# A change to a kernel

A Trainium2 kernel in Tile. Each change is traced through the code before it is run; then its result is given, and at the end why.

## The inputs

The reference program's inputs, by name, type and shape:

~~~text
x: float32 [4, 512, 512]
itok_BxS_13_99985: int32 [4, 512]
ctx_2048: float32 [4, 512, 512]
L0_ffn_norm_w: float32 [512]
L0_ffn_gate_w: float32 [32, 512]
L0_ffn_w13: float32 [32, 512, 512]
L0_ffn_w2: float32 [32, 256, 512]
L0_ffn_shared_gate_w: float32 [512, 256]
L0_ffn_shared_up_w: float32 [512, 256]
L0_ffn_shared_down_w: float32 [256, 512]
~~~

## The kernel

This version passes the check below. Parts that the changes do not touch are left out, as marked.

~~~python
import math
from contextlib import ExitStack, nullcontext
import concourse.bass as bass
import concourse.tile as tile
from concourse import mybir
from concourse.masks import make_identity, make_upper_triangular
from concourse._compat import with_exitstack
F32 = mybir.dt.float32
I32 = mybir.dt.int32
U32 = mybir.dt.uint32
AF = mybir.ActivationFunctionType
ALU = mybir.AluOpType
AX = mybir.AxisListType
PSUM = bass.MemoryType.PSUM
DRAM = bass.MemoryType.DRAM
P = 128
T = 2048
D = 512
DC = D // P
GT = 4
G = T // (GT * P)
EX = 4
NT = T // P
XB = NT + EX - 1
E = 32
K = 4
C = 512
CM = 256
MJ = CM // P
I = 256
IC = I // P
XA, XWA = 8, 64
XZ, XWB = 20, 32
XPA, XPB = P // XWA, P // XWB
NXA = XA // XPA
NX = NXA + (XZ - XA) // XPB
SL = CM + XWA
NS = E * SL
RW = D + 2 * K + 1
FAR = 20000.0
PAD = P
F16 = mybir.dt.float16
TOKENS_PER_EXPERT = 25000 // EX
LN_EPS = 1e-5
RMS_EPS = 1e-6
EXP_ZERO = -87.33654
# ... lines 47 to 61 left out
):
    nc = tc.nc
    const = ctx.enter_context(tc.tile_pool(name="const", bufs=1))
    dram = ctx.enter_context(tc.tile_pool(name="dram", bufs=1, space=DRAM))
    keep = ctx.enter_context(tc.tile_pool(name="keep", bufs=1))
    small = ctx.enter_context(tc.tile_pool(name="small", bufs=2))
    ps_t = ctx.enter_context(tc.tile_pool(name="ps_t", bufs=2, space=PSUM))
    ps_m = ctx.enter_context(tc.tile_pool(name="ps_m", bufs=3, space=PSUM))
    ps_o = ctx.enter_context(tc.tile_pool(name="ps_o", bufs=2, space=PSUM))
    ps_s = ctx.enter_context(tc.tile_pool(name="ps_s", bufs=1, space=PSUM))
    second = ctx.enter_context(ExitStack())
    mid = second.enter_context(tc.tile_pool(name="mid", bufs=2, side="right"))
    cols = second.enter_context(tc.tile_pool(name="cols", bufs=2, side="right"))
    first = ctx.enter_context(ExitStack())
    ctx_pool = first.enter_context(tc.tile_pool(name="ctx", bufs=1))
    xpool = first.enter_context(tc.tile_pool(name="xpool", bufs=2))
    h_dram = dram.tile([T, RW], F32, name="h_dram")
    s_dram = dram.tile([NS + P, RW], F32, name="s_dram")
    eo_last = dram.tile([E, D], F32, name="eo_last")
    tok_sb = const.tile([P, NT], I32, name="tok_sb")
    nc.sync.dma_start(tok_sb, tok)
    acc = keep.tile([P, NT, D], F32, name="acc")
    cT = ctx_pool.tile([P, EX, DC, D], F32, name="cT")
    for e in range(EX):
        nc.scalar.dma_start(cT[:, e], ctxT[e].rearrange("(c p) f -> p c f", p=P))
    gate_sb = const.tile([P, DC, E], F32, name="gate_sb")
    nc.scalar.dma_start(gate_sb, gateT.rearrange("(c p) e -> p c e", p=P))
    nw = const.tile([P, DC], F32, name="nw")
    nc.scalar.dma_start(nw, norm_w)
    shw13 = keep.tile([P, DC, 2 * I], F32, name="shw13")
    nc.scalar.dma_start(shw13[:, :, :I], sh_gate.rearrange("(c p) f -> p c f", p=P))
    nc.scalar.dma_start(shw13[:, :, I:], sh_up.rearrange("(c p) f -> p c f", p=P))
    shw2 = keep.tile([P, IC, D], F32, name="shw2")
    nc.scalar.dma_start(shw2, sh_down.rearrange("(c p) d -> p c d", p=P))
    def const_iota(shape, pattern, name, base=0, channel=0):
        t = const.tile(shape, F32, name=name)
        nc.gpsimd.iota(t, pattern, base=base, channel_multiplier=channel, allow_small_or_imprecise_dtypes=True)
        return t
    iota_q = const_iota([P, P], [[1, P]], "iota_q")
    tri = const.tile([P, P], F32, name="tri")
    make_upper_triangular(nc, tri, val=1.0, diag=False)
    tok1 = const_iota([P, NT], [[1, NT]], "tok1", base=1, channel=NT)
    ident = const.tile([P, P], F32, name="ident")
    ones = const.tile([P, P], F32, name="ones")
    nc.vector.memset(ones, 1.0)
    mhalf = const.tile([P, 2, GT], F32, name="mhalf")
    nc.vector.memset(mhalf, -0.5)
    iota_e = const_iota([P, E], [[1, E]], "iota_e")
    row_b = const_iota([P, XB], [[P, XB]], "row_b", channel=1)
    spare = const_iota([P, 1], [[0, 1]], "spare", base=NS, channel=1)
    spare_n = const_iota([P, 1], [[0, 1]], "spare_n", base=-NS - 1, channel=-1)
    ones16 = const.tile([P, P], F16, name="ones16")
    nc.vector.memset(ones16, 1.0)
    tri16 = const.tile([P, P], F16, name="tri16")
    nc.vector.tensor_copy(tri16, tri)
    make_identity(nc, ident)
    stack = const.tile([P, E], F32, name="stack")
    nc.vector.tensor_reduce(stack, ident.rearrange("p (c e) -> p e c", e=E), AX.X, ALU.add)
    minus = const.tile([P, 2], F32, name="minus")
    nc.vector.memset(minus, -1.0)
    euler = const.tile([P, GT, K], F32, name="euler")
    nc.vector.memset(euler, math.e)
    def rank_rows():
        rank_x = const_iota([P, NX], [[XPA, NX]], "rank_x")
        nc.gpsimd.iota(
            rank_x[:, NXA:], [[XPB, NX - NXA]], base=XA, channel_multiplier=0, allow_small_or_imprecise_dtypes=True
        )
        part = const.tile([P, 2], F32, name="part")
# ... lines 130 to 137 left out
        nc.vector.tensor_scalar(rank_x[:, NXA:], rank_x[:, NXA:], part[:, 1:2], None, ALU.add)
        return rank_x
    def split(s, pool, name):
        shape = list(s.shape)
        si = pool.tile(shape, I32, tag="si", name="si")
        nc.vector.tensor_copy(si, s)
        both = []
        for op, by, n in ((ALU.arith_shift_right, 7, "blk"), (ALU.bitwise_and, P - 1, "row")):
            vi = pool.tile(shape, I32, tag="vi" + n, name="vi")
            nc.vector.tensor_single_scalar(vi, si, by, op)
            v = pool.tile(shape, F32, tag=n, name=f"{n}_{name}")
            nc.vector.tensor_copy(v, vi)
            both.append(v)
        return both
    def sums(src, shape, axis, n, pool, name):
        a = src
        by = 1
        while by < n:
            b = pool.tile(shape, F32, tag=f"sum{by % 3}", name=f"{name}{by}")
# ... lines 157 to 165 left out
    def behind(ins, other, kind=mybir.DependencyClass.NoSync):
        tc.add_manual_dep(
            ins.ins,
            other.ins.name,
            mybir.DependencyInfo(kind, mybir.DependencyReason.DATA),
            reason="order",
        )
    def apart(ins, others, reason):
        for o in others:
            tc.declare_no_dep(ins.ins, o.ins, reason=reason)
    ge = ctx_pool.tile([P, EX + 1, NT], F32, name="ge")
# ... lines 177 to 180 left out
    xm = ctx_pool.tile([P, EX, NT], F32, name="xm")
    nc.vector.tensor_tensor(xm, ge[:, :EX, :], ge[:, 1:, :], ALU.subtract)
    xcum = sums(xm, [P, EX, NT], 2, NT, ctx_pool, "xcum")
    px = ps_s.tile([P, 2, EX], F32, tag="sm", name="px")
    for n, m in enumerate((ones, tri)):
        nc.tensor.matmul(px[:, n, :], m, xcum[:, :, NT - 1], start=True, stop=True)
    xs_ = ctx_pool.tile([P, EX + 1], F32, name="xs_")
# ... lines 188 to 190 left out
    xo = ctx_pool.tile([P, EX], F32, name="xo")
    nc.vector.scalar_tensor_tensor(xo, px[:, 1, :], -1.0, xs_[:, :EX], ALU.add, ALU.add)
    xv = ctx_pool.tile([P, EX, NT], F32, name="xv")
    nc.vector.tensor_tensor(xv, xcum, xo.unsqueeze(2).to_broadcast([P, EX, NT]), ALU.add)
    nc.vector.tensor_tensor(xv, xv, xm, ALU.mult)
    xrow = const.tile([P, NT], F32, name="xrow")
    nc.vector.tensor_reduce(xrow, xv.rearrange("p e t -> p t e"), AX.X, ALU.add)
    xblk, xq = split(xrow, ctx_pool, "x")
    xa = ctx_pool.tile([P, NT, P], F16, name="xa")
    xbt = ctx_pool.tile([P, NT, NT], F32, name="xbt")
    xb16 = ctx_pool.tile([P, NT, NT], F16, name="xb16")
# ... lines 202 to 208 left out
    pi = ps_s.tile([P, NT], F32, tag="sm", name="pi")
# ... lines 210 to 212 left out
    xtok = const.tile([P, NT], I32, name="xtok")
    nc.vector.tensor_scalar(xtok, pi, -1.0, None, ALU.add)
    ends = ctx_pool.tile([P, 2 * EX], F32, name="ends")
# ... lines 216 to 218 left out
    xn = ctx_pool.tile([P, EX], F32, name="xn")
    nc.vector.tensor_tensor(xn, xs_[:, 1:], xs_[:, :EX], ALU.subtract)
    some = ctx_pool.tile([P, EX], F32, name="some")
    nc.vector.tensor_scalar(some, xn, 0.0, None, ALU.is_gt)
    cum = ctx_pool.tile([P, EX + 1], F32, name="cum")
# ... lines 224 to 228 left out
    shift = ctx_pool.tile([P, EX], F32, name="shift")
    nc.vector.tensor_tensor(shift, cum[:, :EX], fl[:, :EX], ALU.subtract)
    step = ctx_pool.tile([P, 3, EX - 1], F32, name="step")
# ... lines 232 to 235 left out
    xb = ctx_pool.tile([P, XB, EX - 1], F32, name="xb")
# ... lines 237 to 242 left out
    be = ctx_pool.tile([P, XB], F32, name="be")
    nc.vector.tensor_reduce(be, xb, AX.X, ALU.add)
    be_i = ctx_pool.tile([P, XB], I32, name="be_i")
    nc.vector.tensor_copy(be_i, be)
    of = ctx_pool.tile([P, 3, XB], F32, name="of")
    xbs = ctx_pool.tile([P, 3, XB, EX - 1], F32, name="xbs")
# ... lines 249 to 255 left out
    xw = ctx_pool.tile([P, XB], F32, name="xw")
    nc.vector.tensor_tensor(xw, of[:, 0, :], row_b, ALU.add)
    valid = ctx_pool.tile([P, XB], F32, name="valid")
# ... lines 259 to 262 left out
    bl_i = ctx_pool.tile([P, XB], I32, name="bl_i")
    nc.vector.tensor_copy(bl_i, xw)
    nc.vector.tensor_single_scalar(bl_i, bl_i, 7, ALU.arith_shift_right)
    xmv = ctx_pool.tile([P, NT, 2], F32, name="xmv")
    xr = ctx_pool.tile([P, NT], F32, name="xr")
    loads, roots, powers, reads, adds_x, fronts = [], [], [], [], [], []
    on_pool = []
    def in_turn(ins):
        if on_pool:
            behind(ins, on_pool[-1])
        on_pool.append(ins)
    def x_block(j):
        ins = nc.gpsimd.indirect_dma_start(
            out=acc[:, j, :],
            out_offset=None,
            in_=x,
            in_offset=bass.IndirectOffsetOnAxis(ap=xtok[:, j : j + 1], axis=0),
        )
        apart(ins, reads + adds_x, "of blocks before")
        loads.append(ins)
        in_turn(ins)
    def x_moments(j):
        st = small.tile([P, nc.vector.BN_STATS_DIM], F32, tag="st", name=f"st_a{j}")
        ins = nc.vector.bn_stats(st, acc[:, j, :])
        nc.vector.bn_aggr(xmv[:, j, :], st)
        return ins
    def x_root(j, n=1):
        js = slice(j, j + n)
        ve = small.tile([P, GT], F32, tag="ve", name="ve")
        nc.vector.tensor_scalar(ve[:, :n], xmv[:, js, 1], LN_EPS, None, ALU.add)
        ins = nc.gpsimd.tensor_tensor(xr[:, js], ve[:, :n], mhalf[:, 0, :n], ALU.pow)
        apart(ins, powers, "of blocks before")
        roots.extend([ins] * n)
        in_turn(ins)
    def queued(after_):
        return tc.issue_after(after_.ins) if after_ is not None else nullcontext()
    downs, ups_ = [], []
    off = {}
    hn_, xT_, aT_, ups, act, made = {}, {}, {}, {}, {}, {}
    def x_norm(b):
        with queued(downs[-1] if downs else None):
            off[b] = nc.tensor.value_load(be_i[0:1, b : b + 1], min_val=0, max_val=EX - 1)
        with queued(adds_x[-1] if adds_x else None):
            dv = nc.vector.value_load(bl_i[0:1, b : b + 1], min_val=0, max_val=NT - 1)
        with queued(reads[-1] if reads else None):
            ac = nc.scalar.value_load(bl_i[0:1, b : b + 1], min_val=0, max_val=NT - 1)
        rv = xpool.tile([P, 2], F32, tag="rv", name="rv", bufs=3)
        ins = nc.vector.tensor_tensor(rv[:, 0:1], xr[:, bass.ds(dv, 1)], valid[:, b : b + 1], ALU.mult)
        apart(ins, [q for q in roots[b + 1 :] if q not in roots[: b + 1]], "of blocks that come later")
        powers.append(ins)
        nc.vector.scalar_tensor_tensor(
            rv[:, 1:2], xmv[:, bass.ds(dv, 1), 0], -1.0, rv[:, 0:1], ALU.mult, ALU.mult
        )
        hn_[b] = xpool.tile([P, D], F32, tag="hn", name="hn")
        ins = nc.scalar.activation(
            hn_[b],
            acc[:, bass.ds(ac, 1), :].rearrange("p o d -> p (o d)"),
            AF.Identity,
            bias=rv[:, 1:2],
            scale=rv[:, 0:1],
        )
        apart(ins, fronts, "of blocks that are done")
        apart(ins, loads[b + 1 :], "of blocks that come later")
        reads.append(ins)
    def turn_block(src, tag, name, eng):
        tp = ps_t.tile([P, DC, P], F32, tag="tp", name="tp")
        for c in range(DC):
            nc.tensor.transpose(tp[:, c, :], src[:, c * P : (c + 1) * P], ident)
        t = xpool.tile([P, DC, P], F32, tag=tag, name=name)
        if eng is nc.scalar:
            nc.scalar.copy(t, tp)
        else:
            nc.vector.tensor_copy(t, tp)
        return t
    def up(b, cs):
        if cs[0] == 0:
            ups[b] = ps_m.tile([P, D], F32, tag="mm", name="pp")
        for c in cs:
            ins = nc.tensor.matmul(
                ups[b],
                xT_[b][:, c, :],
                cT[:, bass.ds(off[b], 1), c, :].rearrange("p o f -> p (o f)"),
                start=(c == 0),
                stop=(c == DC - 1),
            )
        ups_.append(ins)
    def gate(b):
        s = xpool.tile([P, D], F32, tag="s", name="s")
        nc.scalar.activation(s, ups[b], AF.Silu)
        act[b] = xpool.tile([P, D], F32, tag="a", name="a")
        made[b] = nc.vector.tensor_tensor(act[b], s, ups[b], ALU.mult)
    def down(b):
        po = ps_o.tile([P, D], F32, tag="po", name="po")
        for f in range(DC):
            ins = nc.tensor.matmul(
                po,
                aT_[b][:, f, :],
# ... lines 360 to 362 left out
            )
        downs.append(ins)
        with queued(made[b]):
            dv = nc.vector.value_load(bl_i[0:1, b : b + 1], min_val=0, max_val=NT - 1)
        row = acc[:, bass.ds(dv, 1), :].rearrange("p o d -> p (o d)")
        ins = nc.vector.tensor_tensor(row, row, po, ALU.add)
# ... lines 369 to 371 left out
    def xattn():
        def fetched(*js):
            for j in js:
                x_block(j)
        fetched(0, 1)
        for b in range(2):
            x_moments(b)
            x_root(b)
            x_norm(b)
            fetched(2 + b)
        xT_[0] = turn_block(hn_[0], "xT", "xT", nc.vector)
        up(0, range(DC))
        gate(0)
        xT_[1] = turn_block(hn_[1], "xT", "xT", nc.vector)
        for b in range(2, GT):
            x_moments(b)
            x_root(b)
            fetched(*range(GT + 6 * (b - 2), GT + 6 * (b - 1)))
        x_norm(2)
        for b in range(XB):
            if b % 2 == 0 and GT + 2 * b < NT:
                for j in range(GT + 2 * b, GT + 2 * b + GT):
                    st = x_moments(j)
                blanks(b // 2, st)
                x_root(GT + 2 * b, GT)
            if b + 3 < XB:
                x_norm(b + 3)
            if b + 1 < XB:
                up(b + 1, range(DC // 2))
            aT_[b] = turn_block(act[b], "aT", "aT", nc.scalar)
            if b + 1 < XB:
                up(b + 1, range(DC // 2, DC))
                gate(b + 1)
            n = b - (XB - NT) - 2
            if n >= 0:
                turn_row(n, ups_[-1])
            if b + 2 < XB:
                xT_[b + 2] = turn_block(hn_[b + 2], "xT", "xT", nc.vector)
            if n >= 0 and n % GT == GT - 1:
                route(n // GT)
            down(b)
            j = b - (XB - NT)
            if j >= 1:
                norm(j - 1)
            if j >= 0:
                settle(j)
            if j >= GT + 4:
                scatter(j - GT - 4)
            for late_, what in ((2, choose), (3, spread), (4, number)):
                if j >= late_ and (j - late_) % GT == GT - 1:
                    what((j - late_) // GT)
    hs, h2T, tops = {}, {}, {}
    row_puts, out_puts, out_puts_l = [], [], []
    slot = const.tile([P, NT, K], I32, name="slot")
    before_ = [const.tile([P, E], F16, name=f"before{g}") for g in range(G + 1)]
    nc.vector.memset(before_[0], 0.0)
    mv2 = cols.tile([P, NT, 2], F32, name="mv2", bufs=1)
    rs = cols.tile([P, NT, 2], F32, name="rs", bufs=1)
    nb = cols.tile([P, NT, 2], F32, name="nb", bufs=1)
    r1 = cols.tile([P, NT], F32, name="r1", bufs=1)
    def settle(j):
        st = small.tile([P, nc.vector.BN_STATS_DIM], F32, tag="st", name=f"st_b{j}")
        nc.vector.bn_stats(st, acc[:, j, :])
        nc.vector.bn_aggr(mv2[:, j, :], st)
        v = mv2[:, j, 1:2]
        nc.vector.tensor_scalar(rs[:, j, 0:1], v, LN_EPS, None, ALU.add)
        nc.vector.scalar_tensor_tensor(rs[:, j, 1:2], rs[:, j, 0:1], RMS_EPS, v, ALU.mult, ALU.add)
        in_turn(nc.gpsimd.tensor_tensor(rs[:, j, :], rs[:, j, :], mhalf[:, 0, :2], ALU.pow))
    def norm(j):
        g, i = j // GT, j % GT
        if i == 0:
            hs[g] = cols.tile([P, GT, RW], F32, tag="h", name=f"h{g}", bufs=3)
        nc.vector.scalar_tensor_tensor(nb[:, j, :], rs[:, j, :], mv2[:, j, 0:1], minus, ALU.mult, ALU.mult)
        nc.vector.tensor_scalar(r1[:, j : j + 1], rs[:, j, 0:1], 1.0, None, ALU.add)
        for dst_, n, scale in ((hs[g][:, i, :D], 1, rs[:, j, 1:2]), (acc[:, j, :], 0, r1[:, j : j + 1])):
            ins = nc.scalar.activation(dst_, acc[:, j, :], AF.Identity, bias=nb[:, j, n : n + 1], scale=scale)
            apart(ins, adds_x[j + XB - NT + 1 :] + reads[j + XB - NT + 1 :], "of blocks that come later")
            fronts.append(ins)
    def turn_row(j, after_):
        g, i = j // GT, j % GT
        if i == 0:
            h2T[g] = cols.tile([P, DC, GT * P], F32, tag="h2T", name=f"h2T{g}", bufs=G)
        tp = ps_t.tile([P, DC, P], F32, tag="tp", name="tp")
        for c in range(DC):
            behind(nc.tensor.transpose(tp[:, c, :], hs[g][:, i, c * P : (c + 1) * P], ident), after_)
        rows = slice(i * P, (i + 1) * P)
        n = DC // 2
        nc.vector.tensor_tensor(
            h2T[g][:, :n, rows], tp[:, :n, :], nw[:, :n].unsqueeze(2).to_broadcast([P, n, P]), ALU.mult
        )
        for c in range(n, DC):
            nc.scalar.mul(h2T[g][:, c, rows], tp[:, c, :], nw[:, c : c + 1])
    def put_rows(table, index, src, puts, group):
        put = nc.gpsimd.indirect_dma_start(
            out=table,
            out_offset=bass.IndirectOffsetOnAxis(ap=index, axis=0),
            in_=src,
            in_offset=None,
        )
        if puts:
            tc.declare_no_dep(put.ins, group=group, reason="they write different rows")
        tc.add_to_no_dep_group(group, put.ins)
        puts.append(put)
        return put
    def route(g):
        pc = ps_t.tile([P, GT * P], F32, tag="tp", name="pc")
        for c in range(DC):
            nc.tensor.matmul(pc[c * E : (c + 1) * E, :], gate_sb[:, c, :], h2T[g][:, c, :], start=True, stop=True)
        lT = tops[g] = mid.tile([P, GT * P], F32, tag="silu", name=f"lT{g}")
        nc.scalar.copy(lT, pc)
    def choose(g):
        lT = tops[g]
        pl = ps_s.tile([P, GT, E], F32, tag="sm", name="pl")
        for i in range(GT):
            nc.tensor.matmul(pl[:, i, :], lT[:, i * P : (i + 1) * P], stack, start=True, stop=True)
        lg = mid.tile([P, GT, E], F32, tag="lg", name=f"lg{g}")
        nc.vector.tensor_copy(lg, pl)
        mx = mid.tile([P, GT], F32, tag="mx", name=f"mx{g}")
        nc.vector.tensor_reduce(mx, lg, AX.X, ALU.max)
        nc.vector.tensor_tensor(lg, lg, mx.unsqueeze(2).to_broadcast([P, GT, E]), ALU.subtract)
        nc.vector.tensor_scalar(lg, lg, EXP_ZERO, None, ALU.max)
        top = mid.tile([P, GT, 8], F32, tag="top", name=f"top{g}")
        idx = mid.tile([P, GT, 8], U32, tag="idx", name=f"idx{g}")
        for i in range(GT):
            nc.vector.max(top[:, i, :], lg[:, i, :])
            nc.vector.max_index(idx[:, i, :], top[:, i, :], lg[:, i, :])
        ex = mid.tile([P, GT, K], F32, tag="ex", name=f"ex{g}")
        nc.vector.memset(ex[:, :, 0:1], 1.0)
        nc.gpsimd.tensor_tensor(ex[:, :, 1:], euler[:, :, 1:], top[:, :, 1:K], ALU.pow)
        tops[g] = idx, ex
    def spread(g):
        h = hs[g]
        idx, ex = tops[g]
        ef = h[:, :, D : D + K]
        ins = nc.vector.tensor_copy(ef, idx[:, :, 0:K])
        if g < G - 1:
            behind(ins, adds_x[-1])
        oh = mid.tile([P, GT, K, E], F32, tag="oh", name=f"oh{g}")
        nc.vector.tensor_tensor(
            oh,
            iota_e.unsqueeze(1).unsqueeze(1).to_broadcast([P, GT, K, E]),
            ef.unsqueeze(3).to_broadcast([P, GT, K, E]),
            ALU.is_equal,
        )
        mask = mid.tile([P, GT, E], F32, tag="mask", name=f"mask{g}")
        nc.vector.tensor_reduce(mask, oh.rearrange("p i k e -> p i e k"), AX.X, ALU.add)
        for i in range(1, GT):
            nc.vector.tensor_tensor(mask[:, i, :], mask[:, i, :], mask[:, i - 1, :], ALU.add)
        own = mid.tile([P, E], F16, tag="own", name=f"own{g}")
        nc.vector.tensor_copy(own, mask[:, GT - 1, :])
        nc.vector.tensor_tensor(before_[g + 1], before_[g], own, ALU.add)
        pn = ps_s.tile([P, E], F32, tag="sm", name="pn")
        for m, src, first_ in ((ones16, before_[g], True), (tri16, own, False)):
            behind(nc.tensor.matmul(pn, m, src, start=first_, stop=not first_), downs[-1])
        tops[g] = oh, mask, pn, ex
    def number(g):
        oh, upto, pn, ex = tops[g]
        h = hs[g]
        ins = nc.vector.tensor_tensor(upto, upto, pn.unsqueeze(1).to_broadcast([P, GT, E]), ALU.add)
        if g < G - 1:
            behind(ins, adds_x[-1])
        nc.vector.tensor_tensor(oh, oh, upto.unsqueeze(2).to_broadcast([P, GT, K, E]), ALU.mult)
        at = mid.tile([P, GT, K], F32, tag="at", name=f"at{g}")
        nc.vector.tensor_reduce(at, oh, AX.X, ALU.add)
        has = mid.tile([P, GT, K], F32, tag="has", name=f"has{g}")
        nc.vector.tensor_scalar(has, at, float(SL), None, ALU.is_le)
        nc.vector.scalar_tensor_tensor(at, hs[g][:, :, D : D + K], float(SL), at, ALU.mult, ALU.add)
        nc.vector.scalar_tensor_tensor(at, at, spare_n, has, ALU.add, ALU.mult)
        nc.vector.tensor_scalar(slot[:, g * GT : (g + 1) * GT, :], at, spare, None, ALU.add)
        sm = mid.tile([P, GT], F32, tag="smx", name=f"smx{g}")
        nc.vector.tensor_reduce(sm, ex, AX.X, ALU.add)
        nc.vector.reciprocal(sm, sm)
        nc.vector.tensor_tensor(
            h[:, :, D + K : D + 2 * K], ex, sm.unsqueeze(2).to_broadcast([P, GT, K]), ALU.mult
        )
        nc.vector.tensor_copy(h[:, :, RW - 1], xtok[:, g * GT : (g + 1) * GT])
        nc.sync.dma_start(
            h_dram[g * GT * P : (g + 1) * GT * P, :].rearrange("(i p) w -> p i w", p=P), h
        )
    def scatter(j):
        g, i = j // GT, j % GT
        for k in range(K):
            behind(put_rows(s_dram, slot[:, j, k : k + 1], hs[g][:, i, :], row_puts, "rows"), on_pool[-1])
    def ranks():
        pn = ps_s.tile([P, E], F32, tag="sm", name="pn")
        nc.tensor.matmul(pn, ones16, before_[G], start=True, stop=True)
        n_e = slots.tile([P, E], F32, name="n_e")
        nc.vector.tensor_copy(n_e, pn)
        key = slots.tile([P, E], F32, name="key")
        nc.vector.scalar_tensor_tensor(key, n_e, float(E), iota_e, ALU.mult, ALU.subtract)
        grid = slots.tile([P, E, E], F32, tag="grid", name="grid")
        nc.vector.tensor_tensor(
            grid,
            key.unsqueeze(1).to_broadcast([P, E, E]),
            key.unsqueeze(2).to_broadcast([P, E, E]),
            ALU.is_gt,
        )
        rank = slots.tile([P, E], F32, name="rank")
        nc.vector.tensor_reduce(rank, grid, AX.X, ALU.add)
        def of(ranks_, n, name):
            pick = grid[:, :n, :]
            nc.vector.tensor_tensor(
                pick,
                ranks_.unsqueeze(2).to_broadcast([P, n, E]),
                rank.unsqueeze(1).to_broadcast([P, n, E]),
                ALU.is_equal,
            )
            nc.vector.tensor_tensor(pick, pick, iota_e.unsqueeze(1).to_broadcast([P, n, E]), ALU.mult)
            er = const.tile([P, n], F32, name=name)
            nc.vector.tensor_reduce(er, pick, AX.X, ALU.add)
            return er
        er = of(iota_e, E, "er")
        er_i = const.tile([P, E], I32, name="er_i")
        nc.vector.tensor_copy(er_i, er)
        er_x = of(rank_x, NX, "er_x")
        lim = slots.tile([P, E], F32, name="lim")
        more = slots.tile([P, E], F32, name="more")
# ... lines 589 to 592 left out
        over = slots.tile([P, 1], F32, name="over")
        nc.vector.tensor_reduce(over, lim, AX.X, ALU.add)
        over_i = const.tile([P, 1], I32, name="over_i")
        nc.vector.tensor_copy(over_i, over)
        return er, er_x, er_i, over_i
    def glu_up(xT, w13t, name):
        aT = cols.tile([P, IC, GT * P], F32, tag="aT", name=f"aT_{name}")
        for f in range(IC):
            pg = ps_m.tile([P, GT * P], F32, tag="mm", name="pg")
            pu = ps_m.tile([P, GT * P], F32, tag="mm", name="pu")
            for ps, fo in ((pg, f), (pu, IC + f)):
                for c in range(DC):
                    ins = nc.tensor.matmul(
                        ps, w13t[:, c, fo * P : (fo + 1) * P], xT[:, c, :], start=(c == 0), stop=(c == DC - 1)
                    )
            if f == 0:
                first_half = ins
            s = mid.tile([P, GT * P], F32, tag="silu", name="s")
            nc.scalar.activation(s, pg, AF.Silu)
            nc.vector.tensor_tensor(aT[:, f, :], s, pu, ALU.mult)
        return aT, first_half
    def glu_down(aT, w2t, i):
        po = ps_o.tile([P, D], F32, tag="po", name="po")
        for f in range(IC):
            nc.tensor.matmul(po, aT[:, f, i * P : (i + 1) * P], w2t[:, f, :], start=(f == 0), stop=(f == IC - 1))
        return po
    def shared(g, aT):
        for i in range(GT):
            j = g * GT + i
            po = glu_down(aT, shw2, i)
            nc.vector.tensor_tensor(acc[:, j, :], acc[:, j, :], po, ALU.add)
            put_rows(out, xtok[:, j : j + 1], acc[:, j, :], out_puts, "base")
    none = xpool.tile([P, RW], F32, name="none", bufs=1)
    nc.gpsimd.memset(none, 0.0)
    nc.sync.dma_start(out[T:, :], none[:, :D])
    nc.gpsimd.iota(none[:, RW - 1 :], [[0, 1]], base=T, channel_multiplier=1, allow_small_or_imprecise_dtypes=True)
    def blanks(n, after_):
        m = -(-NS // P // (NT // GT - 1))
        n0, n1 = n * m, min((n + 1) * m, NS // P)
        ins = nc.sync.dma_start(
            s_dram[n0 * P : n1 * P, :].rearrange("(n p) w -> p n w", p=P),
            none.unsqueeze(1).to_broadcast([P, n1 - n0, RW]),
        )
        behind(ins, after_, mybir.DependencyClass.Sync)
    xattn()
    aT_s = {}
    aT_s[0], up_s = glu_up(h2T[0], shw13, "s0")
    rank_x = rank_rows()
    norm(NT - 1)
    turn_row(NT - 2, downs[-1])
    turn_row(NT - 1, up_s)
    route(G - 1)
    choose(G - 1)
    spread(G - 1)
    number(G - 1)
    for j in range(NT - GT - 4, NT):
        scatter(j)
    first.close()
    late = ctx.enter_context(tc.tile_pool(name="late", bufs=2))
    wts_a = ctx.enter_context(tc.tile_pool(name="wts_a", bufs=2))
    third = ctx.enter_context(ExitStack())
    slots = third.enter_context(tc.tile_pool(name="slots", bufs=1))
# ... lines 655 to 659 left out
    def weights(r, e=None):
        wts = wts_a if r % 6 < 2 else wts_b
        if e is None:
            e = expert(r)
        a = wts.tile([P, DC, 2 * I], F32, tag="w13", name=f"w13_{r}")
        load(a, w13[bass.ds(e, 1)].rearrange("o (c p) f -> p (o c) f", p=P))
        b = wts.tile([P, IC, D], F32, tag="w2", name=f"w2_{r}")
        load(b, w2[bass.ds(e, 1)].rearrange("o (c p) d -> p (o c) d", p=P))
        return a, b
    s_rows = s_dram[:NS, :].rearrange("(e s) w -> e s w", s=SL)
    on_sync = []
    def load(*args):
        on_sync.append(nc.sync.dma_start(*args))
    def expert(r):
        with queued(on_sync[-4] if len(on_sync) >= 4 else None):
            return nc.sync.value_load(er_i[0:1, r : r + 1], min_val=0, max_val=E - 1)
    def fetch(r):
        xg = late.tile([P, MJ, RW], F32, tag="xg", name=f"xg_{r}", bufs=AHEAD + 1)
        load(xg, s_rows[bass.ds(expert(r), 1), :CM, :].rearrange("o (j p) w -> p (o j) w", p=P))
        return xg
    def fetch_x(rs_, name):
        m = P // len(rs_)
        xg = last.tile([P, 1, RW], F32, tag="xg_x", name=f"xg_{name}", bufs=2)
        num = last.tile([P, XPB], F32, tag="num_x", name=f"num_{name}", bufs=2)
        for i, r in enumerate(rs_):
            rows = s_rows[bass.ds(expert(r), 1), CM : CM + m, :].rearrange("o s w -> (o s) w")
            load(xg[i * m : (i + 1) * m, 0, :], rows)
            load(num[:m, i : i + 1], rows[:, RW - 1 :])
        to = last.tile([P, XPB], I32, tag="to_x", name=f"to_{name}", bufs=3)
        nc.vector.tensor_copy(to[:m, : len(rs_)], num[:m, : len(rs_)])
        return xg, to
    def tokens_of(xg, name):
        to = last.tile([P, MJ], I32, tag="to", name=f"to_{name}", bufs=4)
        nc.vector.tensor_copy(to, xg[:, :, RW - 1])
        return to
    def given(xg, e, name, last_=None):
        n = xg.shape[1]
        ws = last.tile([P, n, K], F32, tag=f"ws{n}", name=f"ws_{name}", bufs=2)
        ins = nc.vector.scalar_tensor_tensor(
            ws, xg[:, :, D : D + K], e, xg[:, :, D + K : D + 2 * K], ALU.is_equal, ALU.mult
        )
        if last_ is not None:
            behind(ins, last_)
        wt = last.tile([P, n], F32, tag=f"wt{n}", name=f"wt_{name}", bufs=3)
        nc.vector.tensor_reduce(wt, ws, AX.X, ALU.add)
        return wt
    def turn(xg, name):
        n = xg.shape[1] * P
        xT = (late if n > P else last).tile([P, DC, n], F32, tag=f"xT{n}", name=f"xT_{name}", bufs=2)
        h = 2 if n > P else DC
        for c0 in range(0, DC, h):
            tp = ps_t.tile([P, h, n], F32, tag="tp", name="tp")
            for c in range(h):
                for i in range(n // P):
                    nc.tensor.transpose(
                        tp[:, c, i * P : (i + 1) * P], xg[:, i, (c0 + c) * P : (c0 + c + 1) * P], ident
                    )
            if c0 == 0:
                nc.vector.tensor_tensor(
                    xT[:, c0 : c0 + h, :], tp, nw[:, c0 : c0 + h].unsqueeze(2).to_broadcast([P, h, n]), ALU.mult
                )
            else:
                for c in range(h):
                    nc.scalar.mul(xT[:, c0 + c, :], tp[:, c, :], nw[:, c0 + c : c0 + c + 1])
        return xT
    adds = {}
    def weighted(po, wt, name, tag):
        eo = last.tile([P, D], F32, tag=tag, name=f"eo_{name}", bufs=4 if tag == "eo" else 2)
        nc.scalar.mul(eo, po, wt)
        return eo
    def push(eo, dst, group=None):
        put = nc.gpsimd.indirect_dma_start(
            out=out,
            out_offset=bass.IndirectOffsetOnAxis(ap=dst, axis=0),
            in_=eo,
            in_offset=None,
            compute_op=ALU.add,
        )
        if group is not None:
            if group in adds:
                tc.declare_no_dep(put.ins, group=group, reason="of one expert: other rows")
            tc.add_to_no_dep_group(group, put.ins)
            adds[group] = put
    def up_rank(xT, w13t, name):
        pg = ps_m.tile([P, IC, CM], F32, tag="mm", name="pg")
        pu = ps_m.tile([P, IC, CM], F32, tag="mm", name="pu")
        for ps, f0 in ((pg, 0), (pu, IC)):
            for f in range(IC):
                for c in range(DC):
                    nc.tensor.matmul(
                        ps[:, f, :],
                        w13t[:, c, (f0 + f) * P : (f0 + f + 1) * P],
                        xT[:, c, :],
                        start=(c == 0),
                        stop=(c == DC - 1),
                    )
        s = last.tile([P, IC, CM], F32, tag="silu", name="s", bufs=2)
        nc.scalar.activation(s, pg, AF.Silu)
        aT = last.tile([P, IC, CM], F32, tag="aTm", name=f"aT_{name}", bufs=2)
        return aT, nc.vector.tensor_tensor(aT, s, pu, ALU.mult)
    def down_rank(aT, w2t, wt, to, r):
        for j in range(MJ):
            po = ps_o.tile([P, D], F32, tag="po", name="po")
            for f in range(IC):
                nc.tensor.matmul(po, aT[:, f, j * P : (j + 1) * P], w2t[:, f, :], start=(f == 0), stop=(f == IC - 1))
            eo = weighted(po, wt[:, j : j + 1], f"{r}_{j}", "eo")
            push(eo, to[:, j : j + 1], f"rank{r}")
    def up_block(xT, ws, name):
        m = P // len(ws)
        pp = ps_m.tile([P, 2 * I], F32, tag="mm", name="pp_x")
        for c in range(DC):
            for i, (w13t, _) in enumerate(ws):
                rr = slice(i * m, (i + 1) * m)
                nc.tensor.matmul(pp[rr, :], xT[:, c, rr], w13t[:, c, :], start=(c == 0), stop=(c == DC - 1))
        s = last.tile([P, I], F32, tag="silu_x", name="s_x", bufs=1)
        nc.scalar.activation(s, pp[:, :I], AF.Silu)
        a = last.tile([P, I], F32, tag="a_x", name=f"a_{name}", bufs=1)
        nc.vector.tensor_tensor(a, s, pp[:, I:], ALU.mult)
        return a
    def turn_block_act(a, name):
        tp = ps_t.tile([P, IC, P], F32, tag="tp", name="tp_x")
        for f in range(IC):
            nc.tensor.transpose(tp[:, f, :], a[:, f * P : (f + 1) * P], ident)
        aT = last.tile([P, IC, P], F32, tag="aTx", name=f"aT_{name}", bufs=1)
        nc.vector.tensor_copy(aT, tp)
        return aT
    def down_block(aT, ws):
        m = P // len(ws)
        po = ps_o.tile([P, D], F32, tag="po", name="po")
        for f in range(IC):
            for i, (_, w2t) in enumerate(ws):
                rr = slice(i * m, (i + 1) * m)
                nc.tensor.matmul(po[rr, :], aT[:, f, rr], w2t[:, f, :], start=(f == 0), stop=(f == IC - 1))
        return po
    after = {}
    for n in range(NX):
        if n < NXA:
            rs_ = range(n * XPA, (n + 1) * XPA)
        else:
            rs_ = range(XA + (n - NXA) * XPB, XA + (n - NXA + 1) * XPB)
        after[rs_[-1]] = (n, rs_)
    AHEAD = 3
    got = {0: fetch(0)}
    wt = [weights(0)]
    got[1] = fetch(1)
    wt.append(weights(1))
    third.close()
    second.close()
    wts_b = ctx.enter_context(tc.tile_pool(name="wts_b", bufs=4))
    last = ctx.enter_context(tc.tile_pool(name="last", bufs=1))
    for r in range(2, AHEAD):
        got[r] = fetch(r)
    xT = turn(got[0], "0")
    pend = None
    parts = []
    for r in range(E):
        if r + AHEAD < E:
            got[r + AHEAD] = fetch(r + AHEAD)
        if r + 2 < E:
            wt.append(weights(r + 2))
        if r in after:
            n_, rs_ = after[r]
            xgx, to_x = fetch_x(rs_, f"x{n_}")
        aT, made = up_rank(xT, wt[r][0], f"r{r}")
        wr = given(got[r], er[:, r : r + 1], f"{r}", made)
        to = tokens_of(got[r], f"{r}")
        if pend:
            n, ws, a, xw, tox = pend
            aTx = turn_block_act(a, f"x{n}")
        if r in after:
            xTx = turn(xgx, f"x{n_}")
            xw_ = given(xgx, er_x[:, n_ : n_ + 1], f"x{n_}", made)
        if r + 1 < E:
            xT = turn(got[r + 1], f"{r + 1}")
        if pend:
            eo = weighted(down_block(aTx, ws), xw[:, 0:1], f"x{n}", "eo_x")
            m = P // len(ws)
            parts += [(eo[i * m : (i + 1) * m, :], tox[:m, i : i + 1]) for i in range(len(ws))]
            pend = None
        down_rank(aT, wt[r][1], wr, to, r)
        if parts:
            push(*parts.pop(0))
        if r in after:
            ws = [wt[q] for q in rs_]
            pend = (n_, ws, up_block(xTx, ws, f"x{n_}"), xw_, to_x)
    for part_ in parts:
        push(*part_)
    slots = ctx.enter_context(tc.tile_pool(name="slots_l", bufs=1))
    need = nc.values_load(over_i[0:1, 0:1], min_val=0, max_val=E)
    with tc.If(need > 0):
        for j in range(NT):
            put_rows(out, xtok[:, j : j + 1], acc[:, j, :], out_puts_l, "base again")
        xrow_i = slots.tile([P, NT], I32, name="xrow_i")
        nc.vector.tensor_copy(xrow_i, xrow)
        ids = slots.tile([P, NT, K], F32, name="ids")
        lost = slots.tile([P, NT, K], F32, name="lost")
        upto = slots.tile([P, NT, E], F32, name="upto")
        def masked(q):
            oh = slots.tile([P, GT, K, E], F32, tag="oh", name=f"oh_l{q}", bufs=2)
            nc.vector.tensor_tensor(
                oh,
                iota_e.unsqueeze(1).unsqueeze(1).to_broadcast([P, GT, K, E]),
                ids[:, q * GT : (q + 1) * GT, :].unsqueeze(3).to_broadcast([P, GT, K, E]),
                ALU.is_equal,
            )
            return oh
        def gathered(table, index, width, tag, name):
            rows = last.tile([P, 1, width], F32, tag=tag, name=name, bufs=2 if tag == "xg_x" else 4)
            nc.gpsimd.indirect_dma_start(
                out=rows[:, 0, :],
                out_offset=None,
                in_=table,
                in_offset=bass.IndirectOffsetOnAxis(ap=index, axis=0),
            )
            return rows
        for t in range(NT):
            rows = gathered(h_dram, xrow_i[:, t : t + 1], RW, "xg_x", f"h_l{t}")
            nc.vector.tensor_copy(ids[:, t, :], rows[:, 0, D : D + K])
            nc.vector.tensor_copy(lost[:, t, :], rows[:, 0, D + K : D + 2 * K])
        for q in range(NT // GT):
            nc.vector.tensor_reduce(
                upto[:, q * GT : (q + 1) * GT, :], masked(q).rearrange("p i k e -> p i e k"), AX.X, ALU.add
            )
        for t in range(1, NT):
            nc.vector.tensor_tensor(upto[:, t, :], upto[:, t, :], upto[:, t - 1, :], ALU.add)
        pn = ps_s.tile([P, E], F32, tag="sm", name="pn_l")
        nc.tensor.matmul(pn, tri, upto[:, NT - 1, :], start=True, stop=True)
        nc.vector.tensor_tensor(upto, upto, pn.unsqueeze(1).to_broadcast([P, NT, E]), ALU.add)
        at = slots.tile([P, NT, K], F32, name="at_l")
        for q in range(NT // GT):
# ... lines 890 to 892 left out
        past = slots.tile([P, NT, K], F32, name="past")
# ... lines 894 to 900 left out
        iota_b = slots.tile([P, n], F32, name="iota_b")
        nc.gpsimd.iota(iota_b, [[1, n]], base=0, channel_multiplier=0, allow_small_or_imprecise_dtypes=True)
        tok1 = slots.tile([P, NT], F32, name="tok1_l")
        nc.gpsimd.iota(tok1, [[1, NT]], base=1, channel_multiplier=NT, allow_small_or_imprecise_dtypes=True)
        xrow1 = slots.tile([P, NT], F32, name="xrow1")
        nc.vector.tensor_scalar(xrow1, xrow, 1.0, None, ALU.add)
        nums = []
        for which, val in (("row", xrow1), ("tok", tok1)):
            pt = ps_s.tile([P, n], F32, tag="sm", name="pt")
            for t in range(NT):
                a = slots.tile([P, K, P], F16, tag="a_one", name="a_one")
                b = slots.tile([P, K, n], F16, tag="b_one", name="b_one")
# ... lines 913 to 921 left out
            num = slots.tile([P, n], F32, name=f"num_{which}")
            nc.vector.tensor_copy(num, pt)
            nums.append(num)
        src = slots.tile([P, n], I32, name="src_l")
        nc.vector.tensor_scalar(src, nums[0], -1.0, 0.0, ALU.add, ALU.max)
        pad = slots.tile([P, n], F32, name="pad_l")
        nc.vector.tensor_scalar(pad, nums[1], 0.0, None, ALU.is_equal)
        pad_row = slots.tile([P, 1], F32, name="pad_row")
        nc.vector.tensor_scalar(pad_row, row_b[:, 0:1], float(T + 1), None, ALU.add)
        nc.vector.scalar_tensor_tensor(pad, pad, pad_row, nums[1], ALU.mult, ALU.add)
        dst = slots.tile([P, n], I32, name="dst_l")
        nc.vector.tensor_scalar(dst, pad, -1.0, None, ALU.add)
        NL = C // P
        for e in range(E):
            w = weights(e, e)
            for b in range(e * NL, (e + 1) * NL):
# ... lines 938 to 941 left out
                if b % NL == NL - 1:
                    tail = last.tile([P, D], F32, tag="eo", name=f"last{e}", bufs=4)
# ... lines 944 to 946 left out
        ids_i = slots.tile([P, NT, K], I32, name="ids_i")
        nc.vector.tensor_copy(ids_i, ids)
        out_i = out[:T, :].rearrange("(p i) d -> p i d", i=NT)
        for t in range(NT):
            o = last.tile([P, D], F32, tag="eo", name=f"o{t}", bufs=4)
# ... lines 952 to 956 left out
def kernel(**inputs):
# ... lines 958 to 960 left out
    def given(name):
        return np.asarray(inputs[name])
# ... lines 963 to 978 left out
    args = [
        nc.dram_tensor(n, a.shape, mybir.dt.from_np(a.dtype), kind="ExternalInput").ap() for n, a in arrays.items()
    ]
    out = nc.dram_tensor("out", (T + PAD, D), F32, kind="ExternalOutput").ap()
# ... lines 983 to 987 left out
~~~

## The check

Each version is built for the chip and then run in the instruction-level simulator with its race detector on. The run must end, and the outputs must be finite and agree with the reference within bounds. A version can fail by a data race, a semaphore race, a deadlock, NaN or inf, wrong values, a read of memory that it has not written, or a refusal by the build. The simulator fills memory that was never written with NaN and refuses most reads of bytes that still belong to an earlier tile. Tile gives a tile its slot at its first write; tiles of one tag take their slots in the order in which the code first writes them, while other ready work may be reordered; a deadlock over slots is found when the kernel is built. The race detector takes semaphore waits and drains, with what follows from them, as order. Queue order serves between TensorE's matmuls and transposes, except in the row-tile case below; on another engine it does not order a compute instruction's write after an earlier compute instruction's read, whatever the distance. It also counts as data races, when nothing orders them, two engines on one PSUM bank and 32-partition quadrant, reads included; two matmuls from different row tiles of one tiling mode into one bank and quadrant; and two Pool instructions in which different Q7 cores both read or both write the same 16 partitions, the cores being counted from each operand's start partition. A wait on an engine's compute instruction covers its earlier compute instructions. Most reads of SBUF or PSUM bytes last written under another tensor's name are refused, padding included.

## Change 1, to the kernel above

~~~diff
--- before.py
+++ after.py
@@ -38,7 +38,7 @@
 NS = E * SL
 RW = D + 2 * K + 1
 FAR = 20000.0
-PAD = P
+PAD = 2 * P
 F16 = mybir.dt.float16
 TOKENS_PER_EXPERT = 25000 // EX
 LN_EPS = 1e-5
@@ -76,7 +76,7 @@
     ctx_pool = first.enter_context(tc.tile_pool(name="ctx", bufs=1))
     xpool = first.enter_context(tc.tile_pool(name="xpool", bufs=2))
     h_dram = dram.tile([T, RW], F32, name="h_dram")
-    s_dram = dram.tile([NS + P, RW], F32, name="s_dram")
+    s_dram = dram.tile([NS + T * K, RW], F32, name="s_dram")
     eo_last = dram.tile([E, D], F32, name="eo_last")
     tok_sb = const.tile([P, NT], I32, name="tok_sb")
     nc.sync.dma_start(tok_sb, tok)
@@ -108,8 +108,7 @@
     nc.vector.memset(mhalf, -0.5)
     iota_e = const_iota([P, E], [[1, E]], "iota_e")
     row_b = const_iota([P, XB], [[P, XB]], "row_b", channel=1)
-    spare = const_iota([P, 1], [[0, 1]], "spare", base=NS, channel=1)
-    spare_n = const_iota([P, 1], [[0, 1]], "spare_n", base=-NS - 1, channel=-1)
+    spare = const_iota([P, NT, K], [[K * P, NT], [P, K]], "spare", base=NS, channel=1)
     ones16 = const.tile([P, P], F16, name="ones16")
     nc.vector.memset(ones16, 1.0)
     tri16 = const.tile([P, P], F16, name="tri16")
@@ -389,11 +388,13 @@
             fetched(*range(GT + 6 * (b - 2), GT + 6 * (b - 1)))
         x_norm(2)
         for b in range(XB):
-            if b % 2 == 0 and GT + 2 * b < NT:
-                for j in range(GT + 2 * b, GT + 2 * b + GT):
-                    st = x_moments(j)
-                blanks(b // 2, st)
-                x_root(GT + 2 * b, GT)
+            j = GT * (b + 1)
+            if j < NT:
+                for i in range(j, j + GT):
+                    st = x_moments(i)
+                x_root(j, GT)
+                if j + GT == NT:
+                    blanks(st)
             if b + 3 < XB:
                 x_norm(b + 3)
             if b + 1 < XB:
@@ -402,6 +403,9 @@
             if b + 1 < XB:
                 up(b + 1, range(DC // 2, DC))
                 gate(b + 1)
+            n = b - (XB - NT) - 4
+            if n >= 0 and n % GT == GT - 1:
+                count(n // GT)
             n = b - (XB - NT) - 2
             if n >= 0:
                 turn_row(n, ups_[-1])
@@ -496,8 +500,11 @@
             nc.vector.max(top[:, i, :], lg[:, i, :])
             nc.vector.max_index(idx[:, i, :], top[:, i, :], lg[:, i, :])
         ex = mid.tile([P, GT, K], F32, tag="ex", name=f"ex{g}")
-        nc.vector.memset(ex[:, :, 0:1], 1.0)
-        nc.gpsimd.tensor_tensor(ex[:, :, 1:], euler[:, :, 1:], top[:, :, 1:K], ALU.pow)
+        if g < G - 1:
+            nc.vector.memset(ex[:, :, 0:1], 1.0)
+            nc.gpsimd.tensor_tensor(ex[:, :, 1:], euler[:, :, 1:], top[:, :, 1:K], ALU.pow)
+        else:
+            nc.scalar.activation(ex, top[:, :, 0:K], AF.Exp)
         tops[g] = idx, ex
     def spread(g):
         h = hs[g]
@@ -520,9 +527,12 @@
         own = mid.tile([P, E], F16, tag="own", name=f"own{g}")
         nc.vector.tensor_copy(own, mask[:, GT - 1, :])
         nc.vector.tensor_tensor(before_[g + 1], before_[g], own, ALU.add)
+        tops[g] = oh, mask, own, ex
+    def count(g):
+        oh, mask, own, ex = tops[g]
         pn = ps_s.tile([P, E], F32, tag="sm", name="pn")
         for m, src, first_ in ((ones16, before_[g], True), (tri16, own, False)):
-            behind(nc.tensor.matmul(pn, m, src, start=first_, stop=not first_), downs[-1])
+            behind(nc.tensor.matmul(pn, m, src, start=first_, stop=not first_), ups_[-1])
         tops[g] = oh, mask, pn, ex
     def number(g):
         oh, upto, pn, ex = tops[g]
@@ -536,15 +546,17 @@
         has = mid.tile([P, GT, K], F32, tag="has", name=f"has{g}")
         nc.vector.tensor_scalar(has, at, float(SL), None, ALU.is_le)
         nc.vector.scalar_tensor_tensor(at, hs[g][:, :, D : D + K], float(SL), at, ALU.mult, ALU.add)
-        nc.vector.scalar_tensor_tensor(at, at, spare_n, has, ALU.add, ALU.mult)
-        nc.vector.tensor_scalar(slot[:, g * GT : (g + 1) * GT, :], at, spare, None, ALU.add)
+        js = slice(g * GT, (g + 1) * GT)
+        nc.vector.scalar_tensor_tensor(at, at, -1.0, spare[:, js, :], ALU.add, ALU.subtract)
+        nc.vector.tensor_tensor(at, at, has, ALU.mult)
+        last_ = nc.vector.tensor_tensor(slot[:, js, :], at, spare[:, js, :], ALU.add)
         sm = mid.tile([P, GT], F32, tag="smx", name=f"smx{g}")
-        nc.vector.tensor_reduce(sm, ex, AX.X, ALU.add)
+        behind(nc.vector.tensor_reduce(sm, ex, AX.X, ALU.add), last_)
         nc.vector.reciprocal(sm, sm)
         nc.vector.tensor_tensor(
             h[:, :, D + K : D + 2 * K], ex, sm.unsqueeze(2).to_broadcast([P, GT, K]), ALU.mult
         )
-        nc.vector.tensor_copy(h[:, :, RW - 1], xtok[:, g * GT : (g + 1) * GT])
+        behind(nc.vector.tensor_copy(h[:, :, RW - 1], xtok[:, g * GT : (g + 1) * GT]), last_)
         nc.sync.dma_start(
             h_dram[g * GT * P : (g + 1) * GT * P, :].rearrange("(i p) w -> p i w", p=P), h
         )
@@ -622,18 +634,19 @@
             po = glu_down(aT, shw2, i)
             nc.vector.tensor_tensor(acc[:, j, :], acc[:, j, :], po, ALU.add)
             put_rows(out, xtok[:, j : j + 1], acc[:, j, :], out_puts, "base")
-    none = xpool.tile([P, RW], F32, name="none", bufs=1)
+    none = xpool.tile([P, MJ, RW], F32, name="none", bufs=1)
     nc.gpsimd.memset(none, 0.0)
-    nc.sync.dma_start(out[T:, :], none[:, :D])
-    nc.gpsimd.iota(none[:, RW - 1 :], [[0, 1]], base=T, channel_multiplier=1, allow_small_or_imprecise_dtypes=True)
-    def blanks(n, after_):
-        m = -(-NS // P // (NT // GT - 1))
-        n0, n1 = n * m, min((n + 1) * m, NS // P)
-        ins = nc.sync.dma_start(
-            s_dram[n0 * P : n1 * P, :].rearrange("(n p) w -> p n w", p=P),
-            none.unsqueeze(1).to_broadcast([P, n1 - n0, RW]),
-        )
-        behind(ins, after_, mybir.DependencyClass.Sync)
+    nc.sync.dma_start(out[T:, :].rearrange("(j p) d -> p j d", p=P), none[:, :, :D])
+    nc.gpsimd.iota(
+        none[:, :, RW - 1 :], [[P, MJ], [0, 1]], base=T, channel_multiplier=1, allow_small_or_imprecise_dtypes=True
+    )
+    def blanks(after_):
+        for j in range(MJ):
+            ins = nc.sync.dma_start(
+                s_dram[:NS, :].rearrange("(n j p) w -> p j n w", j=MJ, p=P)[:, j],
+                none[:, j : j + 1, :].to_broadcast([P, NS // P // MJ, RW]),
+            )
+            behind(ins, after_, mybir.DependencyClass.Sync)
     xattn()
     aT_s = {}
     aT_s[0], up_s = glu_up(h2T[0], shw13, "s0")
@@ -644,6 +657,7 @@
     route(G - 1)
     choose(G - 1)
     spread(G - 1)
+    count(G - 1)
     number(G - 1)
     for j in range(NT - GT - 4, NT):
         scatter(j)
@@ -685,12 +699,9 @@
             rows = s_rows[bass.ds(expert(r), 1), CM : CM + m, :].rearrange("o s w -> (o s) w")
             load(xg[i * m : (i + 1) * m, 0, :], rows)
             load(num[:m, i : i + 1], rows[:, RW - 1 :])
-        to = last.tile([P, XPB], I32, tag="to_x", name=f"to_{name}", bufs=3)
-        nc.vector.tensor_copy(to[:m, : len(rs_)], num[:m, : len(rs_)])
-        return xg, to
-    def tokens_of(xg, name):
-        to = last.tile([P, MJ], I32, tag="to", name=f"to_{name}", bufs=4)
-        nc.vector.tensor_copy(to, xg[:, :, RW - 1])
+        return xg, num
+    def tokens_of(num, to, last_):
+        behind(nc.vector.tensor_copy(to, num), last_)
         return to
     def given(xg, e, name, last_=None):
         n = xg.shape[1]
@@ -807,6 +818,8 @@
     second.close()
     wts_b = ctx.enter_context(tc.tile_pool(name="wts_b", bufs=4))
     last = ctx.enter_context(tc.tile_pool(name="last", bufs=1))
+    to_all = last.tile([P, E, MJ], I32, name="to_all")
+    to_x = last.tile([P, NX, XPB], I32, name="to_x")
     for r in range(2, AHEAD):
         got[r] = fetch(r)
     xT = turn(got[0], "0")
@@ -819,16 +832,18 @@
             wt.append(weights(r + 2))
         if r in after:
             n_, rs_ = after[r]
-            xgx, to_x = fetch_x(rs_, f"x{n_}")
+            xgx, num_x = fetch_x(rs_, f"x{n_}")
         aT, made = up_rank(xT, wt[r][0], f"r{r}")
         wr = given(got[r], er[:, r : r + 1], f"{r}", made)
-        to = tokens_of(got[r], f"{r}")
+        to = tokens_of(got[r][:, :, RW - 1], to_all[:, r, :], made)
         if pend:
             n, ws, a, xw, tox = pend
             aTx = turn_block_act(a, f"x{n}")
         if r in after:
             xTx = turn(xgx, f"x{n_}")
             xw_ = given(xgx, er_x[:, n_ : n_ + 1], f"x{n_}", made)
+            m, n = P // len(rs_), len(rs_)
+            tox_ = tokens_of(num_x[:m, :n], to_x[:m, n_, :n], made)
         if r + 1 < E:
             xT = turn(got[r + 1], f"{r + 1}")
         if pend:
@@ -841,7 +856,7 @@
             push(*parts.pop(0))
         if r in after:
             ws = [wt[q] for q in rs_]
-            pend = (n_, ws, up_block(xTx, ws, f"x{n_}"), xw_, to_x)
+            pend = (n_, ws, up_block(xTx, ws, f"x{n_}"), xw_, tox_)
     for part_ in parts:
         push(*part_)
     slots = ctx.enter_context(tc.tile_pool(name="slots_l", bufs=1))
~~~

### Trace

1. The diff in order.
- `PAD`: 128 to 256; `out` becomes 2304 rows.
- `s_dram`: from NS + 128 to NS + 8192 rows.
- `spare`: from `[P,1]` to `[P,NT,K]`; `spare_n` goes.
- `xattn`: moments and roots move to b = 0, 1, 2, and `blanks(st)` is called once; a `count` call is added.
- `choose`: the last group takes `AF.Exp` on ScalarE.
- `spread`/`count`: the `pn` matmuls (PSUM tag `sm`) move, behind `ups_[-1]`.
- `number`: new slot arithmetic and two NoSync edges.
- `none`: `[P,2,RW]`; new pad store, iota and two blank stores.
- Tail: `count(G-1)`.
- `fetch_x`, `tokens_of`: tags `to` and `to_x` go; persistent `to_all` and `to_x` come, and the copies move later.

2. Constants. SL = 320, NS = 10240, RW = 521, MJ = 2, XPA = 2, XPB = 4, NXA = 4, NX = 7, XB = 19, XB-NT = 3.

3. `spare` runs to 10240 + 15*512 + 3*128 + 127 = 18431. `s_dram` has 18432 rows, so the last index fits. 18431*521 is about 9.6 million elements, below 2^24. The spare rows are never written before a scatter; are they read? `s_rows = s_dram[:NS, :]` stops before them, so no.

4. Slot arithmetic. The old form was (at - NS-1-p)*has + spare. The new one is ((at + -1.0) - spare)*has + spare. With has = 1 this gives at-1, with has = 0 it gives spare. Operands `at`, `spare[:, js, :]` and `has` are all `[P,4,4]` fp32 in SBUF from partition 0, and all values are far below 2^24, hence exact. Each dropped row now has its own spare row, so the puts of group "rows", which are declared free of one another, never share one.

5. Pad store. `out[T:, :].rearrange("(j p) d -> p j d", p=P)` is [128,2,512], and `none[:, :, :D]` is the same shape. All 256 pad rows get zeros. The iota writes column 520 of both j with T + 128j + p after the memset on the same tile. The store reads columns 0..511 only, so it does not matter whether the iota runs before or after it.

6. Blank stores. Rows n*256 + j*128 + p, n in 0..39, cover 80 blocks = 10240 rows. The source `none[:, j : j + 1, :].to_broadcast([P, 40, RW])` matches `p n w`. The source's step of 0 is a repeated source, which the Trainium skill's page on DMA allows; destination elements are named once. Every engine gets 8 partitions times 40 runs, far below 65,535 descriptors. The two stores write disjoint rows, whether or not a wait is placed between them.

7. Do two pushes of group `rank{r}` now meet on a pad row? Expert e starts at 320e, and its 256 rows cover every residue mod 256 exactly once. The blank numbers are therefore distinct over both j. In `fetch_x` at most 64 consecutive rows are used, also distinct, and those pushes carry no group. No duplicate index in one DMA.

8. Time of the blanks. They are traced at b = 2, when j = 12 and j + 4 = 16. The first scatter is at j = 8, b = 11, so all puts come after both stores in program order and overlap them in `s_dram`. `blanks` and `none` are defined before `xattn()`. Could the Sync edge to the `bn_stats` of block 15 close a loop? That instruction waits for load 15, issued from Pool before the main loop, and nothing there waits on a blank store. No cycle.

9. Moments and roots. b = 0: blocks 4..7; b = 1: 8..11; b = 2: 12..15. All loads were issued by `fetched(*range(...))`, 4..9 and 10..15. `x_norm(4)` at b = 1 sees 12 roots; `roots[5:]` minus those in `roots[:5]` leaves only the one of 8..11. The root of 4..7 stays a dependency, so its pow value is waited for. Is the 8..11 exemption true? The old code rests on block number at most b ("of blocks that come later"); merged blocks only lower that number, so `x_norm(4)` reads at most block 4. At b = 2, `x_norm(5)` against 12..15 is the same. In the other direction, `apart(ins, powers, ...)` at b = 2 meets reads of blocks at most 4 against writes of 12..15. Disjoint. Accesses to `xmv` keep their tracked edges.
The variable `j` is set again before `norm` and `settle`; `n` is set again before `turn_row`.

10. `count`. n = j-4, so g = 0,1,2 at j = 7,11,15. `spread(g)` ran at j = 6,10,14 and `number(g)` runs at the end of 7,11,15. `tops[g]` then holds oh, mask, own, ex for `count`, and pn for `number`. Outside, the order choose, spread, count, number holds for g = 3.

11. Does the one `sm` slot deadlock? First writes go pl(0) j=5, pn(0) j=7, pl(1) j=9, pn(1) j=11, and so on. Each is released by a VectorE reader that is traced before the next. The second `pn` matmul waits for `own`, whose chain starts behind `adds_x[-1]` of b = 9 for g = 0; the queue predecessor of both is `up(11)`. The add of b = 10 belongs to `number`, later still. No cycle. The second matmul adds to the same bank as the first, both full row tiles, so TensorE order serves.

12. Exp. top[0] is max minus max = 0 and gives 1; the rest are clamped at -87.33654 and stay finite. Source and destination are `[P,4,4]` in SBUF, the destination written by ScalarE alone, and VectorE reads `ex` with a tracked edge. The Trainium skill's ScalarE page gives exp an error of at most about 187 ULP, about 2e-5 relative, on weights only. The table switch is inserted by the build.

13. `number` edges. The reduce and the `xtok` copy follow `last_` on VectorE, both traced later than it. No backward edge.

14. Main loop. `to_all[:, r, :]` is [P,2] and takes `got[r][:, :, RW - 1]`, written by the fetch. Pushes of r read row r only; row r+1 is other bytes. `to_x[:m, n_, :n]` takes `num_x[:m, :n]`, all of whose columns were loaded for i < n. `tox[:m, i : i + 1]` stays inside it. `to_x` has 7 rows, n_ goes to 6. The remaining entries of `to_x` at m = 32 or 64 are never read.

15. `m, n = P // len(rs_), len(rs_)` overwrites the `n` that came from `pend`. Is it hit with a pending block? `after` has r = 1,3,5,7,11,15,19; pend is set at those and consumed at r+1, never itself in `after`. Even then n serves only the tile's name, and m is recomputed. `num_x` has two slots and its copy sits behind `made` of the same r, so a slot is freed before the third use. No cycle.

16. Space. First phase, roughly: const 5 KB, keep 45 KB, ctx 43 KB, xpool 25 KB with the larger `none`, mid 11 KB, cols 66 KB: about 195 KB against about 208 KiB. Later growth in `last` is 256 + 112 bytes minus the removed tags. Neither is near the limit.

17. The removed `spare_n` and the reshaped `spare` have no other printed use. The left-out fallback lines and those of `down`, `ranks` and `kernel` cannot be judged.

18. Weighing. Every suspicion closed. The riskiest new access is the earlier pow write of `xr` beside the dynamic `xr` reads exempted from it; it is closed by the `roots[b + 1 :]` filter and block numbers at most b. Second is the moved `pn` in the single `sm` slot, closed by the first-write order. The forecast is a pass.

Verdict before the run: it passes the check (chance of passing: 85 in 100).

### Result

The version passed the check. It also gave the right result on a Trainium2 chip.

## Why change 1 passed

A near version produced NaN or inf:

~~~text
NonfiniteError: s_dram_91 has 6252 nan elements, 18.75%
~~~

From that version to this one (the hunks that bear on the fault; 13 others are left out):

~~~diff
--- before.py
+++ after.py
@@ -390,9 +389,11 @@
         x_norm(2)
         for b in range(XB):
-            if b % 2 == 0 and GT + 2 * b < NT:
-                for j in range(GT + 2 * b, GT + 2 * b + GT):
-                    st = x_moments(j)
-                pass
-                x_root(GT + 2 * b, GT)
+            j = GT * (b + 1)
+            if j < NT:
+                for i in range(j, j + GT):
+                    st = x_moments(i)
+                x_root(j, GT)
+                if j + GT == NT:
+                    blanks(st)
             if b + 3 < XB:
                 x_norm(b + 3)
@@ -623,16 +635,17 @@
             nc.vector.tensor_tensor(acc[:, j, :], acc[:, j, :], po, ALU.add)
             put_rows(out, xtok[:, j : j + 1], acc[:, j, :], out_puts, "base")
-    none = xpool.tile([P, RW], F32, name="none", bufs=1)
+    none = xpool.tile([P, MJ, RW], F32, name="none", bufs=1)
     nc.gpsimd.memset(none, 0.0)
-    nc.sync.dma_start(out[T:, :], none[:, :D])
-    nc.gpsimd.iota(none[:, RW - 1 :], [[0, 1]], base=T, channel_multiplier=1, allow_small_or_imprecise_dtypes=True)
-    def blanks(n, after_):
-        m = -(-NS // P // (NT // GT - 1))
-        n0, n1 = n * m, min((n + 1) * m, NS // P)
-        ins = nc.sync.dma_start(
-            s_dram[n0 * P : n1 * P, :].rearrange("(n p) w -> p n w", p=P),
-            none.unsqueeze(1).to_broadcast([P, n1 - n0, RW]),
-        )
-        behind(ins, after_, mybir.DependencyClass.Sync)
+    nc.sync.dma_start(out[T:, :].rearrange("(j p) d -> p j d", p=P), none[:, :, :D])
+    nc.gpsimd.iota(
+        none[:, :, RW - 1 :], [[P, MJ], [0, 1]], base=T, channel_multiplier=1, allow_small_or_imprecise_dtypes=True
+    )
+    def blanks(after_):
+        for j in range(MJ):
+            ins = nc.sync.dma_start(
+                s_dram[:NS, :].rearrange("(n j p) w -> p j n w", j=MJ, p=P)[:, j],
+                none[:, j : j + 1, :].to_broadcast([P, NS // P // MJ, RW]),
+            )
+            behind(ins, after_, mybir.DependencyClass.Sync)
     xattn()
     aT_s = {}
~~~

The rule comes from the check: memory never written is filled with NaN, and a version can fail by reading it. Scatters fill only the used slots of `s_dram`, while `fetch` reads a fixed span of every expert and `fetch_x` a further one of the experts of ranks 0 to 19. So the easiest break is a slot row that nobody wrote. In the passing version `if j + GT == NT: blanks(st)` runs once, at b = 2 (j = 12). Its two stores cover rows n*256 + j*128 + p with n in 0..39, which is 80 blocks of 128, all 10240 rows of `s_dram[:NS, :]`. They are traced before the first scatter at b = 11, so the tracked overlap puts real rows on top.

The near version has `pass` where the kernel before the change had `blanks(b // 2, st)`; its `blanks` is defined but never called. The message counts 6252 = 12 * 521 NaN elements, and 18.75% makes the whole read 33344 = 64 * 521. That is the shape of a 64-row load in `fetch_x` (rows CM to CM + 63) of an expert of the first ranks, with 12 rows unfilled. The load is likely, since the message names only `s_dram_91`. On a chip those rows would hold stale DRAM data, including stale token numbers used as scatter indices (not run).

The trace in hindsight. The forecast was right. Step 6 decided it by recounting full coverage of the 10240 rows, and step 8 placed both stores before every put. Step 18 named the `xr` exemption and the `sm` slot as riskiest and left out the blank fill, whose absence the near run shows to be fatal.

Step 12 is false in "an error of at most about 187 ULP": the page computes 187 only over [-10,10], and inputs here may go down to the clamp at -87.33654; its table-generation budget is 400 ULP, a stop criterion. The result settles that the weights stayed within bounds for the tested input.

Step 11 rests on `adds_x` being filled in the partly left-out `down`. The pass settles its slot doubt and step 16's rough space total.

To carry over. When a change rewrites the code that pre-fills a table whose readers take fixed spans, check that the fill is still called, covers every row those readers can take, and comes before the scatters that overwrite part of it.
